# A change to a kernel

A Trainium2 kernel in raw Bass. Each change is traced through the code before it is run; then its result is given, and at the end why.

## The inputs

From the reference program:

~~~python
kernel_name = 'mk_rec_standalone_d1_rec_r8_a6d737'
_drawn_inputs = setup_inputs
def setup_inputs(seed: int=0):
    np.random.seed(seed)
    _w = jnp.asarray
    def _rec_inputs():
        import jax
        import jax.numpy as jnp
        _rk = jax.random.key(seed)
        r_x = -0.000112629 + 1.00026 * jax.random.normal(jax.random.fold_in(_rk, 1), (1024, 50, 300), jnp.float32)
        r_label_embedding = -1.64977e-06 + 0.999867 * jax.random.normal(jax.random.fold_in(_rk, 2), (1024, 200, 300), jnp.float32)
        return (r_x, r_label_embedding)
    r_x, r_label_embedding = _rec_inputs()
    def _L0_rec_setup():
        import jax, jax.numpy as jnp
        import numpy as np
        E, U, C, T, N, B, K = (300, 300, 4, 8, 50, 512, 200)
        P = E * (E - 1) // 2
        PAD = jnp.float32(-2 ** 32 + 1)
        def _attn_pool(x, mask, w_a, b_a, w_b):
            score = jnp.exp((x @ w_a + b_a) @ w_b)
            score = jnp.where(mask == 0, PAD, score)
            p = jax.nn.softmax(score, axis=1)
            return jnp.einsum('bne,bn->be', x, p[..., 0])
        key = jax.random.key(seed)
        ks = jax.random.split(key, 20)
        s = 0.02
        return {'x': jax.random.normal(ks[0], (B, N, E), jnp.float32), 'label_embedding': jax.random.normal(ks[1], (B, K, U), jnp.float32), 'w1': jax.random.normal(ks[2], (E, T), jnp.float32) * s, 'b1': jnp.zeros((T,), jnp.float32), 'w2': jax.random.normal(ks[3], (T, 1), jnp.float32) * s, 'w3': jax.random.normal(ks[4], (E, T), jnp.float32) * s, 'b3': jnp.zeros((T,), jnp.float32), 'w4': jax.random.normal(ks[5], (T, 1), jnp.float32) * s, 'w5': jax.random.normal(ks[6], (2 * E, E), jnp.float32) * s, 'b5': jnp.zeros((E,), jnp.float32), 'w6': jax.random.normal(ks[7], (E, E), jnp.float32) * s, 'b6': jnp.zeros((E,), jnp.float32), 'w7': jax.random.normal(ks[8], (P, E), jnp.float32) * s, 'b7': jnp.zeros((E,), jnp.float32), 'w8': jax.random.normal(ks[9], (2 * E, U), jnp.float32) * s, 'b8': jnp.zeros((U,), jnp.float32), 'v': jax.random.uniform(ks[10], (E, C), jnp.float32)}
    _L0_rec_all = _L0_rec_setup()
    _L0_rec_in = {k: v for k, v in _L0_rec_all.items() if k in ('w1', 'b1', 'w2', 'w3', 'b3', 'w4', 'w5', 'b5', 'w6', 'b6', 'w7', 'b7', 'w8', 'b8', 'v')}
    del _L0_rec_all
    return {'r_x': r_x, 'r_label_embedding': r_label_embedding, 'L0_rec_w1': _L0_rec_in['w1'], 'L0_rec_b1': _L0_rec_in['b1'], 'L0_rec_w2': _L0_rec_in['w2'], 'L0_rec_w3': _L0_rec_in['w3'], 'L0_rec_b3': _L0_rec_in['b3'], 'L0_rec_w4': _L0_rec_in['w4'], 'L0_rec_w5': _L0_rec_in['w5'], 'L0_rec_b5': _L0_rec_in['b5'], 'L0_rec_w6': _L0_rec_in['w6'], 'L0_rec_b6': _L0_rec_in['b6'], 'L0_rec_w7': _L0_rec_in['w7'], 'L0_rec_b7': _L0_rec_in['b7'], 'L0_rec_w8': _L0_rec_in['w8'], 'L0_rec_b8': _L0_rec_in['b8'], 'L0_rec_v': _L0_rec_in['v']}
def setup_inputs(seed=0):
    import zlib
    import numpy as np
    out = dict(_drawn_inputs(seed))
    spreads = {'L0_rec_b1': (0.0, 0.8),
     'L0_rec_b3': (0.0, 0.8),
     'L0_rec_b5': (0.0, 0.1),
     'L0_rec_b6': (0.0, 0.1),
     'L0_rec_b7': (0.0, 0.1),
     'L0_rec_b8': (0.0, 0.1)}
    factors = {'L0_rec_w1': 8.0, 'L0_rec_w2': 8.0, 'L0_rec_w3': 8.0, 'L0_rec_w4': 8.0}
    for name, (base, spread) in spreads.items():
        noise = np.random.default_rng([zlib.crc32(name.encode()), seed]).standard_normal(out[name].shape)
        drawn = base * np.exp(spread * noise) if base else spread * noise
        out[name] = jnp.asarray(drawn.astype(out[name].dtype))
    for name, factor in factors.items():
        out[name] = (out[name] * factor).astype(out[name].dtype)
    return out
~~~

## The kernel

This version passes the check below.

~~~python
from contextlib import ExitStack
import concourse.bass as bass
import numpy as np
from concourse import mybir
F32 = mybir.dt.float32
U32 = mybir.dt.uint32
BF16 = mybir.dt.bfloat16
ALU = mybir.AluOpType
ACT = mybir.ActivationFunctionType
AX = mybir.AxisListType
P = 128
E = 300
PAD = float(-2 ** 32 + 1)
REST = E - 2 * P
QUAD = 4
CUSTOM = (4, 4, 1)
def unit_table():
    units, buf = [], 0
    for k in range(16):
        first = 1 if k == 0 else 0
        units.append(("A", buf, first, QUAD - first))
        units.append(("B", buf, 0, QUAD))
        buf += 1
    for k in range(16):
        units.append(("B", buf, 0, QUAD if k < 15 else QUAD - 1))
        units.append(("A", buf, 0, QUAD))
        buf += 1
    for k in range(11):
        units.append(("A", buf, 0, QUAD))
        units.append(("B", buf, 0, QUAD))
        buf += 1
    for n in CUSTOM:
        units.append(("own", buf, 0, n))
        buf += 2
    return units, buf
def tile_rows():
    p = np.arange(P)
    base = {"A": p, "B": P + p}
    units, _ = unit_table()
    tiles = []
    for left, buf, j0, n in units:
        for j in range(j0, j0 + n):
            if left == "own":
                break
            if buf < 16:
                right = (p + QUAD * buf + j) % P
            elif buf < 32:
                right = P + (p + QUAD * (buf - 16) + j + 1) % P
            else:
                right = 2 * P + (p + QUAD * (buf - 32) + j) % REST
            tiles.append((base[left], right))
    half = np.concatenate([np.arange(64), P + np.arange(64)])
    tiles.append((half, half + 64))
    for i in range(7):
        q = p % REST
        tiles.append((2 * P + q, 2 * P + (q + 3 * i + 1 + p // REST) % REST))
    left, right = np.full(P, -1), np.full(P, -1)
    for r in range(4):
        for j in range(7):
            left[7 * r + j] = 2 * P + 40 + r
            right[7 * r + j] = 2 * P + (40 + r + 3 * j + 3) % REST
    left[28:50], right[28:50] = 2 * P + np.arange(22), 2 * P + np.arange(22) + 22
    tiles.append((left, right))
    return np.array([t[0] for t in tiles]), np.array([t[1] for t in tiles])
LAST_ROWS = 50
UNITS, BUFS = unit_table()
NU = len(UNITS)
NT = sum(u[3] for u in UNITS)
UNIT_TILE = [sum(u[3] for u in UNITS[:k]) for k in range(NU + 1)]
def rec_kernel(nc, x, label, w13, w24, w5, w6, w8, bcols, b8, w7p, vleft, vright, out):
    B, N, _ = x.shape
    K = label.shape[1]
    HID = w24.shape[0]
    VC = vleft.shape[1] // NT
    CHUNKS = [(c * P, min(P, E - c * P)) for c in range((E + P - 1) // P)]
    NCH = len(CHUNKS)
    NBT = B // P
    GB = 2
    G = NBT // GB
    L = GB * P
    NS = 2 * NBT
    GS = 2 * GB
    FOLD = 8
    UB = P // FOLD
    M = 2 * UB
    PARTS = P // 2 // UB
    TM, LEFT = N // FOLD, N % FOLD
    T = TM + 1
    TT = PARTS * T
    CUTS = [(0, T)] if T <= 7 else [(0, 7), (7, T)]
    CHUNK = [(j, t0, t1) for j in range(PARTS) for t0, t1 in CUTS]
    XT = max(t1 - t0 for _, t0, t1 in CHUNK)
    XCH = len(CHUNK)
    XROWS = 2 * TT
    XSLOTS = 6
    ROUNDS = [1 << k for k in range(FOLD.bit_length() - 1)]
    LR = 5
    LC = K // LR
    LSLOTS = 5
    SSLOTS = 3
    CSLOTS = 4
    WSLOTS = 3
    WUNITS = 2
    NWB = (NU + WUNITS - 1) // WUNITS
    AHEAD = 2
    WCOLS = WUNITS * QUAD * E
    HEAD_ROWS = 7
    X_UNTIL = 68
    LABEL_FROM = 8
    ctx = ExitStack()
    with ctx:
        def sb(name, shape, dt=F32):
            return ctx.enter_context(nc.sbuf_tensor(name, shape, dt))
        def sem(name):
            return ctx.enter_context(nc.semaphore(name))
        xring = sb("xring", [P, XSLOTS, XT, E])
        lring = sb("lring", [P, LSLOTS, LR, E])
        wring = sb("wring", [P, WSLOTS, WCOLS])
        sring = sb("sring", [P, SSLOTS, QUAD * L])
        cring = sb("cring", [P, CSLOTS, QUAD * L])
        hT = sb("hT", [P, 2, NCH, L])
        f6T = sb("f6T", [P, NCH, L])
        poolT = sb("poolT", [P, NCH, 2, L])
        flat = sb("flat", [P, 2, E])
        flat7 = sb("flat7", [P, GB, E])
        f7T = sb("f7T", [P, GB, NCH, P])
        wts = sb("wts", [P, TT, 2, UB])
        out8 = sb("out8", [P, 2 * GB, E])
        score = sb("score", [P, GB, K])
        w5sb = sb("w5sb", [P, 2 * NCH, E])
        w6sb = sb("w6sb", [P, NCH, E])
        w8sb = sb("w8sb", [P, 2 * NCH, E])
        ubc = sb("ubc", [P, 2, E + 1])
        onehot = sb("onehot", [P, UB])
        both = sb("both", [P, 2, UB])
        headmask = sb("headmask", [P, 2])
        den = sb("den", [P, 2, 2])
        denjunk = sb("denjunk", [P, 2])
        ident = sb("ident", [P, P])
        ones = sb("ones", [1, P])
        brow = sb("brow", [1, E])
        bcol = sb("bcol", [P, 3, NCH])
        gcol = sb("gcol", [P, NT])
        small = sb("small", [P, 3, 2, 3 * TT + 3 * PARTS])
        junk = sb("junk", [P, 2, 2, E], BF16)
        absjunk = sb("absjunk", [P, 2, E], BF16)
        absum = sb("absum", [P, 3, TT])
        masked = sb("masked", [P, 3, TT])
        padv = sb("padv", [P, 1])
        tick = sb("tick", [P, 1])
        w1T = sb("w1T", [HID, 2, E + 1])
        w2sb = sb("w2sb", [HID, 2])
        w2bc = sb("w2bc", [HID, 2, P])
        scratch = wring[:].rearrange("p s c -> p (s c)")
        vl, vr, vp = (scratch[:, k * NT * VC:(k + 1) * NT * VC] for k in range(3))
        A_ROWS, B_ROWS = P + 64, P + 65
        C_ROWS = P + REST - 1
        hrows = [nc.dram_tensor(f"hrows{k}", [A_ROWS + B_ROWS + C_ROWS, L], F32, kind="Internal").ap()
                 for k in range(2)]
        A0, B0, C0 = 0, A_ROWS, A_ROWS + B_ROWS
        bank = [ctx.enter_context(nc.psum_tensor(f"bank{k}", [P, 512], F32)) for k in range(8)]
        acc, pooled, side = bank[0:4], bank[4:6], bank[6:8]
        setup_in = sem("setup_in")
        v_in = sem("v_in")
        w_in = sem("w_in")
        consts = sem("consts")
        vconsts = sem("vconsts")
        set_mm = sem("set_mm")
        u_ready = sem("u_ready")
        g_ready = sem("g_ready")
        x_in = [sem(f"x_in{k}") for k in range(XSLOTS)]
        l_in = [sem(f"l_in{k}") for k in range(LSLOTS)]
        s_in = [sem(f"s_in{k}") for k in range(SSLOTS)]
        w7_in = [sem(f"w7_in{k}") for k in range(WSLOTS)]
        dots_done = sem("dots_done")
        abs_done = sem("abs_done")
        exp_done = sem("exp_done")
        link = sem("link")
        max_done = sem("max_done")
        prob_raw = sem("prob_raw")
        den_done = sem("den_done")
        wts_done = sem("wts_done")
        x_used = sem("x_used")
        pool_out = sem("pool_out")
        side_mm = sem("side_mm")
        side_ev = sem("side_ev")
        h_ready = sem("h_ready")
        h_stored = sem("h_stored")
        c_ready = sem("c_ready")
        c_used = sem("c_used")
        w7_ready = sem("w7_ready")
        f7_out = sem("f7_out")
        out8_ready = sem("out8_ready")
        l_used = sem("l_used")
        out_stored = [sem(f"out_stored{k}") for k in range(2)]
        dots = [small[:, k, :, 0:TT] for k in range(3)]
        expo = [small[:, k, :, TT:2 * TT] for k in range(3)]
        prob = [small[:, k, :, 2 * TT:3 * TT] for k in range(3)]
        maxi = [small[:, k, :, 3 * TT:3 * TT + PARTS] for k in range(3)]
        maxo = [small[:, k, :, 3 * TT + PARTS:3 * TT + 2 * PARTS] for k in range(3)]
        part = [small[:, k, :, 3 * TT + 2 * PARTS:3 * TT + 3 * PARTS] for k in range(3)]
        by_part = lambda a: a.rearrange("p h (j t) -> p h j t", t=T)
        x_v = x.rearrange("(s b) n e -> s b n e", b=UB)
        label_v = label.rearrange("(m p) (c r) e -> m p c r e", p=P, r=LR)
        out_v = out.rearrange("(m p) k -> m p k", p=P)
        TAIL_STEPS = GB * LC
        ROWS = [(c, t, hd) for c, (_, t0, t1) in enumerate(CHUNK) for t in range(t0, t1) for hd in range(2)]
        def x_landed(n):
            loads = lambda m: 1 + LEFT if CHUNK[m % XCH][2] == T else 1
            return 16 * sum(loads(m) for m in range(n % XSLOTS, n + 1, XSLOTS))
        def x_rows_by(ph, u):
            if ph == -1:
                return min((u + 1) * HEAD_ROWS, GS * XROWS)
            if ph >= G - 1:
                return 0
            return GS * XROWS * min(u + 1, X_UNTIL) // X_UNTIL
        x_row_counts = [x_rows_by(0, u) - (x_rows_by(0, u - 1) if u else 0) for u in range(NU)]
        def label_level(with_x):
            rows = [x_row_counts[u] if with_x else 0 for u in range(NU)]
            level = 0.0
            while sum(max(0.0, level - rows[u]) for u in range(LABEL_FROM, NU)) < GB * K:
                level += 0.01
            share = [max(0.0, level - rows[u]) if u >= LABEL_FROM else 0.0 for u in range(NU)]
            return [min(GB * K, int(sum(share[:u + 1]) + 0.5)) for u in range(NU - 1)] + [GB * K]
        label_done = {True: label_level(True), False: label_level(False)}
        def labels_by(ph, u):
            if ph < 1 or u < 0:
                return 0
            return min((u + 1) * LR, GB * K) if ph == G else label_done[ph < G - 1][u]
        def x_end(ph, s):
            u = 0
            while x_rows_by(ph, u) < (s + 1) * XROWS:
                u += 1
            return u
        def after_half(ph, u, head, late):
            if ph >= G - 1:
                return []
            back = head if ph == -1 else late
            return [s for s in range(GS) if x_end(ph, s) + back == u]
        def last_step(ph):
            return {-1: x_end(-1, GS - 1) + 7, G: TAIL_STEPS}.get(ph, NU)
        EXP, SOFT, MAX, WEIGH = (0, 0), (1, 1), (1, 1), (2, 2)
        POOL, DEN, POOL_OUT = (2, 3), (3, 4), (3, 4)
        TURN, TURN_OUT = (4, 5), (4, 6)
        MIX, MIX_OUT = (5, 7), (5, 8)
        X_LOAD = (3, 4)
        F7_OUT, F7_TURN, F7_TURNED, OUT8, OUT8_OUT = 1, 1, 2, 3, 4
        F6, F6_OUT = 10, 11
        block = ctx.enter_context(nc.Block())
        @block.sync
        def _(sp):
            def rows_in(dst, src, s):
                full = E // P
                sp.dma_start(dst[:, 0:full, :], src[0:full * P, :].rearrange("(c p) n -> p c n", p=P)).then_inc(s, 16)
                sp.dma_start(dst[0:E - full * P, full, :], src[full * P:E, :]).then_inc(s, 16)
            def x_load(n, main=True, left=True):
                j, t0, t1 = CHUNK[n % XCH]
                src, slot, s = x_v[n // XCH * PARTS + j], xring[:, n % XSLOTS], x_in[n % XSLOTS]
                if main:
                    rows = src[:, 0:FOLD * TM, :].rearrange("b (f t) e -> b f (t e)", f=FOLD)
                    z = min(t1, TM)
                    sp.dma_start(slot[:, 0:z - t0, :].rearrange("p t e -> p (t e)"),
                                 rows[:, :, t0 * E:z * E]).then_inc(s, 16)
                if left and t1 == T:
                    for f in range(LEFT):
                        sp.dma_start(slot[f:P:FOLD, TM - t0, :], src[:, FOLD * TM + f, :]).then_inc(s, 16)
            def l_load(n):
                sp.dma_start(lring[:, n % LSLOTS], label_v[n // LC, :, n % LC]).then_inc(l_in[n % LSLOTS], 16)
            def turned(g, row, pitch, rows, tiles):
                return bass.AP(hrows[g % 2].tensor, row * L, [[L, rows], [pitch * L, tiles], [1, L]])
            def s_load(n):
                g, buf = n // BUFS, n % BUFS
                slot, s = sring[:, n % SSLOTS], s_in[n % SSLOTS]
                if buf == 0:
                    sp.wait_ge(h_stored, 16 * 8 * (g + 1))
                if buf < 43:
                    row = (A0 + QUAD * buf if buf < 16 else B0 + QUAD * (buf - 16) + 1 if buf < 32
                           else C0 + QUAD * (buf - 32))
                    src = bass.AP(hrows[g % 2].tensor, row * L, [[L, P], [1, QUAD * L]])
                    sp.dma_start(slot, src).then_inc(s, 16)
                    return
                tiles = slot.rearrange("p (j l) -> p j l", l=L)
                own, left = (buf - 43) // 2, (buf - 43) % 2
                if own < 2:
                    j0 = 1 - own
                    if own == 0:
                        half = 0 if left else 64
                        sp.dma_start(tiles[0:64, 0, :], hrows[g % 2][A0 + half:A0 + half + 64]).then_inc(s, 16)
                        sp.dma_start(tiles[64:P, 0, :], hrows[g % 2][B0 + half:B0 + half + 64]).then_inc(s, 16)
                    i0, ni = (0, 3) if own == 0 else (3, 4)
                    for k, (r0, r1) in enumerate(((0, REST), (REST, 2 * REST), (2 * REST, P))):
                        src = turned(g, C0, 0, r1 - r0, ni) if left else turned(g, C0 + 3 * i0 + 1 + k, 3, r1 - r0, ni)
                        sp.dma_start(tiles[r0:r1, j0:j0 + ni, :], src).then_inc(s, 16)
                else:
                    for r in range(4):
                        pitch = 0 if left else 3 * L
                        row = C0 + 40 + r + (0 if left else 3)
                        src = bass.AP(hrows[g % 2].tensor, row * L, [[pitch, 7], [1, L]])
                        sp.dma_start(tiles[7 * r:7 * r + 7, 0, :], src).then_inc(s, 16)
                    row = C0 + (0 if left else 22)
                    sp.dma_start(tiles[28:LAST_ROWS, 0, :], hrows[g % 2][row:row + 22]).then_inc(s, 16)
            sp.dma_start(w1T[:], w13.rearrange("h (k e) -> h k e", k=2)).then_inc(setup_in, 16)
            sp.dma_start(w2sb[:], w24).then_inc(setup_in, 16)
            for n in range(XSLOTS):
                x_load(n, left=False)
            sp.wait_ge(vconsts, 1)
            for n in range(XSLOTS):
                x_load(n, main=False)
            rows_in(w5sb[:, 0:NCH], w5[0:E, :], w_in)
            rows_in(w5sb[:, NCH:2 * NCH], w5[E:2 * E, :], w_in)
            rows_in(w6sb, w6, w_in)
            rows_in(w8sb[:, 0:NCH], w8[0:E, :], w_in)
            rows_in(w8sb[:, NCH:2 * NCH], w8[E:2 * E, :], w_in)
            sp.dma_start(brow[:], b8.rearrange("(o e) -> o e", o=1)).then_inc(w_in, 16)
            sp.dma_start(bcol[:].rearrange("p k c -> p (k c)"), bcols).then_inc(w_in, 16)
            for ph in range(-1, G + 1):
                if ph == 0:
                    for n in range(SSLOTS):
                        s_load(n)
                    for n in range(LSLOTS):
                        l_load(n)
                for u in range(last_step(ph)):
                    if 0 <= ph < G:
                        done = [b for b in range(BUFS) if u == (2 * b + 1 if b < 43 else 86 + (b - 43) // 2)]
                        for b in done:
                            n = ph * BUFS + b + SSLOTS
                            if n < G * BUFS:
                                sp.wait_ge(c_ready, ph * NU + u + 1)
                                s_load(n)
                    l0 = max(0, ph - 1) * GB * LC
                    for n in range(l0 + labels_by(ph, u - 1) // LR, l0 + labels_by(ph, u) // LR):
                        if n + LSLOTS < NBT * LC:
                            sp.wait_ge(l_used, n + 1)
                            l_load(n + LSLOTS)
                    for s in after_half(ph, u, *X_LOAD):
                        sp.wait_ge(x_used, (ph + 1) * GS + s + 1)
                        for c in range(XCH):
                            n = ((ph + 1) * GS + s) * XCH + c
                            if n + XSLOTS < NS * XCH:
                                x_load(n + XSLOTS)
        @block.gpsimd
        def _(pool):
            ki = [0]
            def step(ins):
                ki[0] += 1
                ins.then_inc(consts, 1)
                pool.wait_ge(consts, ki[0])
            step(nc.gpsimd.memset(ident[:], 0.0))
            step(nc.gpsimd.affine_select(out=ident[:], in_=ident[:], compare_op=ALU.not_equal, fill=1.0,
                                         base=0, pattern=[[-1, P]], channel_multiplier=1))
            def rows_out(g):
                pool.wait_ge(h_ready, 3 * (g + 1))
                h, dst = hT[:, g % 2], hrows[g % 2]
                pool.dma_start(dst[A0:A0 + P], h[:, 0, :]).then_inc(h_stored, 16)
                pool.dma_start(dst[A0 + P:A0 + A_ROWS], h[0:A_ROWS - P, 0, :]).then_inc(h_stored, 16)
                pool.dma_start(dst[B0:B0 + P], h[:, 1, :]).then_inc(h_stored, 16)
                pool.dma_start(dst[B0 + P:B0 + B_ROWS], h[0:B_ROWS - P, 1, :]).then_inc(h_stored, 16)
                for r in range(0, C_ROWS, REST):
                    n = min(REST, C_ROWS - r)
                    pool.dma_start(dst[C0 + r:C0 + r + n], h[0:n, 2, :]).then_inc(h_stored, 16)
            def scores_out(m):
                pool.wait_ge(l_used, (m + 1) * LC)
                pool.dma_start(out_v[m], score[:, m % GB, :]).then_inc(out_stored[m % GB], 16)
            rows_out(0)
            for g in range(1, G):
                if g >= 2:
                    scores_out((g - 2) * GB)
                rows_out(g)
                if g >= 2:
                    for b in range(1, GB):
                        scores_out((g - 2) * GB + b)
            for m in range((G - 2) * GB, NBT):
                scores_out(m)
            for b in range(GB):
                pool.wait_ge(out_stored[b], 16 * G)
        @block.tensor
        def _(pe):
            ops = [0]
            def side_bank():
                ops[0] += 1
                if ops[0] > 2:
                    pe.wait_ge(side_ev, ops[0] - 2)
                return side[(ops[0] - 1) % 2]
            def turn(src):
                dst = side_bank()
                for c, (o, n) in enumerate(CHUNKS):
                    mm = pe.transpose(dst[0:n, c * P:(c + 1) * P], src[:, o:o + n], ident[:])
                mm.then_inc(side_mm, 1)
            def pool_rows(s):
                if s >= 2:
                    pe.wait_ge(pool_out, s - 1)
                pe.wait_ge(wts_done, 2 * (s + 1))
                dst = pooled[s % 2]
                for t in range(T):
                    for j in range(PARTS):
                        c = next(c for c in range(XCH) if CHUNK[c][0] == j and CHUNK[c][1] <= t < CHUNK[c][2])
                        pe.matmul(dst[j * M:(j + 1) * M, 0:E], wts[:, j * T + t].rearrange("p h b -> p (h b)"),
                                  xring[:, (s * XCH + c) % XSLOTS, t - CHUNK[c][1], :], start=(t == 0), stop=(t == T - 1))
                for j in range(PARTS):
                    mm = pe.matmul(dst[j * M:(j + 1) * M, E:E + 2], both[:].rearrange("p h b -> p (h b)"),
                                   part[s % 3][:, :, j], start=True, stop=True)
                mm.then_inc(x_used, 1)
            def mix(g):
                pe.wait_ge(w_in, 16 * 12)
                pe.wait_ge(side_ev, ops[0])
                for o, n in CHUNKS:
                    dst = side_bank()
                    for q in range(2 * NCH):
                        nk = CHUNKS[q % NCH][1]
                        mm = pe.matmul(dst[0:n, 0:L], w5sb[0:nk, q, o:o + n], poolT[0:nk, q % NCH, q // NCH, :],
                                       start=(q == 0), stop=(q == 2 * NCH - 1))
                    mm.then_inc(side_mm, 1)
            def linear(g):
                pe.wait_ge(h_ready, 3 * (g + 1))
                for o, n in CHUNKS:
                    dst = side_bank()
                    for c, (_, nk) in enumerate(CHUNKS):
                        mm = pe.matmul(dst[0:n, 0:L], w6sb[0:nk, c, o:o + n], hT[0:nk, g % 2, c, :],
                                       start=(c == 0), stop=(c == NCH - 1))
                    mm.then_inc(side_mm, 1)
            def unit(g, u):
                _, _, j0, n = UNITS[u]
                k = g * NU + u
                if u == 0 and g >= 2:
                    pe.wait_ge(f7_out, (g - 1) * GB)
                pe.wait_ge(c_ready, k + 1)
                pe.wait_ge(w7_ready, k + 1)
                first = UNIT_TILE[u - u % WUNITS]
                for j in range(n):
                    t = UNIT_TILE[u] + j
                    rows = P if t < NT - 1 else LAST_ROWS
                    w = wring[0:rows, (g * NWB + u // WUNITS) % WSLOTS, (t - first) * E:(t - first + 1) * E]
                    for b in range(GB):
                        lhs = cring[0:rows, k % CSLOTS, (j0 + j) * L + b * P:(j0 + j) * L + (b + 1) * P]
                        mm = pe.matmul(acc[(g * GB + b) % 4][:, 0:E], lhs, w, start=(t == 0), stop=(t == NT - 1))
                mm.then_inc(c_used, 1)
            def last_layer(m):
                dst, b = side_bank(), m % GB
                pe.matmul(dst[:, 0:E], ones[:], brow[:], start=True, stop=False)
                for c, (_, n) in enumerate(CHUNKS):
                    pe.matmul(dst[:, 0:E], f6T[0:n, c, b * P:(b + 1) * P], w8sb[0:n, c, :], start=False, stop=False)
                for c, (_, n) in enumerate(CHUNKS):
                    mm = pe.matmul(dst[:, 0:E], f7T[0:n, b, c, :], w8sb[0:n, NCH + c, :],
                                   start=False, stop=(c == NCH - 1))
                mm.then_inc(side_mm, 1)
            pe.wait_ge(setup_in, 32)
            pe.wait_ge(vconsts, 4)
            for hd in range(2):
                pe.matmul(side[hd][:, 0:E + 1], w2bc[:, hd, :], w1T[:, hd, :],
                          start=True, stop=True).then_inc(set_mm, 1)
            pe.wait_ge(consts, 2)
            pe.wait_ge(u_ready, 2)
            pe.wait_ge(vconsts, 7)
            for ph in range(-1, G + 1):
                for u in range(last_step(ph)):
                    if 0 <= ph < G:
                        unit(ph, u)
                    for s in after_half(ph, u, *POOL):
                        pool_rows((ph + 1) * GS + s)
                    for s in after_half(ph, u, *TURN):
                        pe.wait_ge(pool_out, (ph + 1) * GS + s + 1)
                        turn(flat[:, s % 2, :])
                    if GS - 1 in after_half(ph, u, *MIX):
                        mix(ph + 1)
                    if ph >= 1 and u == F7_TURN:
                        for b in range(GB):
                            pe.wait_ge(f7_out, (ph - 1) * GB + b + 1)
                            turn(flat7[:, b, :])
                    if ph >= 1 and u == OUT8:
                        pe.wait_ge(side_ev, ops[0])
                        for b in range(GB):
                            last_layer((ph - 1) * GB + b)
                    if 0 <= ph < G and u == F6:
                        linear(ph)
        @block.scalar
        def _(act):
            ops = [0]
            def side_bank():
                ops[0] += 1
                act.wait_ge(side_mm, ops[0])
                return side[(ops[0] - 1) % 2]
            def cp(dst, src):
                return nc.scalar.activation(dst, src, ACT.Copy)
            def biased(dst, src, col):
                return nc.scalar.activation(dst, src, ACT.Identity, bias=col)
            def absolute(s, q):
                c, t, _ = ROWS[2 * q]
                n, k = s * XCH + c, s * TT + q
                at = CHUNK[c][0] * T + t
                if t == CHUNK[c][1]:
                    act.wait_ge(x_in[n % XSLOTS], x_landed(n))
                if k >= 2:
                    act.wait_ge(abs_done, k - 1)
                nc.scalar.activation(absjunk[:, k % 2, :], xring[:, n % XSLOTS, t - CHUNK[c][1], :], ACT.Abs,
                                     accum_out=absum[:, s % 3, at:at + 1]).then_inc(abs_done, 1)
            def exps(s):
                act.wait_ge(dots_done, TT * (s + 1))
                for hd in range(2):
                    ins = nc.scalar.activation(expo[s % 3][:, hd, :], dots[s % 3][:, hd, :], ACT.Exp,
                                               bias=ubc[:, hd, E:E + 1])
                ins.then_inc(exp_done, 1)
            def softexp(s):
                k = s % 3
                act.wait_ge(max_done, s + 1)
                nc.scalar.activation(prob[k], expo[k], ACT.Exp).then_inc(prob_raw, 1)
            def pools_out(s):
                act.wait_ge(den_done, 2 * (s + 1))
                nc.scalar.activation(flat[:, s % 2, :], pooled[s % 2][:, 0:E], ACT.Copy,
                                     scale=den[:, s % 2, 1:2]).then_inc(pool_out, 1)
            def pools_turned(s):
                src, b = side_bank(), s % GS * (P // 2)
                for c, (_, n) in enumerate(CHUNKS):
                    ins = cp(poolT[0:n, c, :, b:b + P // 2].rearrange("p h (j u) -> p h j u", u=UB),
                             src[0:n, c * P:(c + 1) * P].rearrange("p (j h u) -> p h j u", h=2, u=UB))
                ins.then_inc(side_ev, 1)
            def features_out(g):
                for c, (_, n) in enumerate(CHUNKS):
                    src = side_bank()
                    biased(hT[0:n, g % 2, c, :], src[0:n, 0:L], bcol[0:n, 0, c:c + 1]).then_inc(side_ev, 1)
                    act.wait_ge(side_ev, ops[0])
                    act.sem_inc(h_ready, 1)
            def linear_out():
                for c, (_, n) in enumerate(CHUNKS):
                    src = side_bank()
                    biased(f6T[0:n, c, :], src[0:n, 0:L], bcol[0:n, 1, c:c + 1]).then_inc(side_ev, 1)
            def f7_turned(b):
                src = side_bank()
                for c, (_, n) in enumerate(CHUNKS):
                    ins = biased(f7T[0:n, b, c, :], src[0:n, c * P:(c + 1) * P], bcol[0:n, 2, c:c + 1])
                ins.then_inc(side_ev, 1)
            def w7_load(n):
                g, k = n // NWB, n % NWB
                a, z = UNIT_TILE[k * WUNITS] * E, UNIT_TILE[min((k + 1) * WUNITS, NU)] * E
                if n >= WSLOTS:
                    before = n - WSLOTS
                    act.wait_ge(c_used, before // NWB * NU + min((before % NWB + 1) * WUNITS, NU))
                act.dma_start(wring[:, n % WSLOTS, 0:z - a], w7p[:, a:z]).then_inc(w7_in[n % WSLOTS], 16)
            def w7_scale(k):
                g, u = k // NU, k % NU
                n = g * NWB + u // WUNITS
                first = UNIT_TILE[u - u % WUNITS]
                if u % WUNITS == 0:
                    act.wait_ge(w7_in[n % WSLOTS], 16 * (n // WSLOTS + 1))
                for t in range(UNIT_TILE[u], UNIT_TILE[u + 1]):
                    w = wring[:, n % WSLOTS, (t - first) * E:(t - first + 1) * E]
                    ins = nc.scalar.activation(w, w, ACT.Copy, scale=gcol[:, t:t + 1])
                ins.then_inc(w7_ready, 1)
            act.dma_start(vl, vleft).then_inc(v_in, 16)
            act.dma_start(vr, vright).then_inc(v_in, 16)
            act.wait_ge(u_ready, 2)
            for ph in range(-1, G + 1):
                if ph == 0:
                    act.wait_ge(g_ready, 2)
                    for n in range(2):
                        w7_load(n)
                    for k in range(AHEAD):
                        w7_scale(k)
                for u in range(last_step(ph)):
                    rows0 = x_rows_by(ph, u - 1) if u else 0
                    for q in range((rows0 + 1) // 2, (x_rows_by(ph, u) + 1) // 2):
                        absolute((ph + 1) * GS + q // TT, q % TT)
                    for s in after_half(ph, u, *EXP):
                        exps((ph + 1) * GS + s)
                    for s in after_half(ph, u, *SOFT):
                        softexp((ph + 1) * GS + s)
                    if 0 <= ph < G:
                        if u % WUNITS == 0 and ph * NWB + u // WUNITS + 2 < G * NWB:
                            w7_load(ph * NWB + u // WUNITS + 2)
                        if ph * NU + u + AHEAD < G * NU:
                            w7_scale(ph * NU + u + AHEAD)
                    for s in after_half(ph, u, *POOL_OUT):
                        pools_out((ph + 1) * GS + s)
                    for s in after_half(ph, u, *TURN_OUT):
                        pools_turned((ph + 1) * GS + s)
                    if GS - 1 in after_half(ph, u, *MIX_OUT):
                        act.wait_ge(w_in, 16 * 12)
                        features_out(ph + 1)
                    if ph >= 1 and u == F7_OUT:
                        act.wait_ge(c_used, ph * NU)
                        for b in range(GB):
                            m = (ph - 1) * GB + b
                            cp(flat7[:, b, :], acc[m % 4][:, 0:E]).then_inc(f7_out, 1)
                    if ph >= 1 and u == F7_TURNED:
                        for b in range(GB):
                            f7_turned(b)
                    if ph >= 1 and u == OUT8_OUT:
                        for b in range(GB):
                            m = (ph - 1) * GB + b
                            src = side_bank()
                            if m >= 2 * GB:
                                act.wait_ge(l_used, (m - 2 * GB + 1) * LC)
                            cp(out8[:, m % (2 * GB), :], src[:, 0:E]).then_inc(side_ev, 1)
                            act.wait_ge(side_ev, ops[0])
                            act.sem_inc(out8_ready, 1)
                    if 0 <= ph < G and u == F6_OUT:
                        linear_out()
        @block.vector
        def _(dve):
            nc.vector.memset(xring[:, :, TM - CUTS[-1][0], :], 0.0).then_inc(vconsts, 1)
            nc.vector.memset(ones[:], 1.0).then_inc(vconsts, 1)
            nc.vector.memset(padv[:], PAD).then_inc(vconsts, 1)
            dve.wait_ge(setup_in, 32)
            nc.vector.tensor_copy(w2bc[:], w2sb[:].unsqueeze(2).to_broadcast([HID, 2, P])).then_inc(vconsts, 1)
            for hd in range(2):
                dve.wait_ge(set_mm, hd + 1)
                nc.vector.tensor_copy(ubc[:, hd, :], side[hd][:, 0:E + 1]).then_inc(u_ready, 1)
            dve.wait_ge(v_in, 32)
            nc.vector.tensor_tensor(vp, vl, vr, ALU.mult).then_inc(g_ready, 1)
            dve.wait_ge(g_ready, 1)
            nc.vector.tensor_reduce(gcol[:], vp.rearrange("p (t c) -> p t c", c=VC), AX.X, ALU.add).then_inc(g_ready, 1)
            dve.wait_ge(u_ready, 2)
            dve.wait_ge(consts, 2)
            nc.vector.tensor_reduce(onehot[:], ident[:].rearrange("p (u f) -> p u f", f=FOLD), AX.X,
                                    ALU.add).then_inc(vconsts, 1)
            nc.vector.tensor_reduce(headmask[:], ident[:].rearrange("p (j h u) -> p h j u", h=2, u=UB), AX.XY,
                                    ALU.add).then_inc(vconsts, 1)
            dve.wait_ge(vconsts, 6)
            nc.vector.tensor_copy(both[:], onehot[:].unsqueeze(1).to_broadcast([P, 2, UB])).then_inc(vconsts, 1)
            dve.wait_ge(vconsts, 7)
            def score_row(s, r):
                c, t, hd = ROWS[r]
                at = CHUNK[c][0] * T + t
                n = s * XCH + c
                if t == CHUNK[c][1] and hd == 0:
                    dve.wait_ge(x_in[n % XSLOTS], x_landed(n))
                k = s * TT + r // 2
                if r % 2 == 0 and k >= 2:
                    dve.wait_ge(dots_done, k - 1)
                ins = nc.vector.scalar_tensor_tensor(
                    out=junk[:, k % 2, r % 2, :], in0=xring[:, n % XSLOTS, t - CHUNK[c][1], :], scalar=1.0,
                    in1=ubc[:, hd, 0:E], op0=ALU.mult, op1=ALU.mult, accum_out=dots[s % 3][:, hd, at:at + 1])
                if r % 2 == 1:
                    ins.then_inc(dots_done, 1)
            LINKS = 3 + 2 * len(ROUNDS)
            def linked(ins, n, j):
                ins.then_inc(link, 1)
                dve.wait_ge(link, n * LINKS + j)
            def carry():
                nc.vector.memset(tick[:], 0.0)
            def maxima(n):
                k = n % 3
                dve.wait_ge(exp_done, n + 1)
                dve.wait_ge(abs_done, (n + 1) * TT)
                linked(nc.vector.tensor_scalar(masked[:, k, :], absum[:, k, :], 0.0, None, ALU.is_equal), n, 1)
                carry()
                for hd in range(2):
                    ins = nc.vector.copy_predicated(expo[k][:, hd, :], masked[:, k, :].bitcast(U32),
                                                    padv[:].to_broadcast([P, TT]))
                linked(ins, n, 2)
                linked(nc.vector.tensor_reduce(maxi[k], by_part(expo[k]), AX.X, ALU.max), n, 3)
                carry()
                for i, d in enumerate(ROUNDS):
                    linked(nc.vector.stream_shuffle(maxo[k], maxi[k], [q ^ d for q in range(32)]), n, 4 + 2 * i)
                    linked(nc.vector.tensor_tensor(maxi[k], maxi[k], maxo[k], ALU.max), n, 5 + 2 * i)
                nc.vector.tensor_tensor(by_part(expo[k]), by_part(expo[k]),
                                        maxi[k].unsqueeze(3).to_broadcast([P, 2, PARTS, T]),
                                        ALU.subtract).then_inc(max_done, 1)
            def weights(n):
                k = n % 3
                dve.wait_ge(prob_raw, n + 1)
                if n >= 1:
                    dve.wait_ge(x_used, n)
                nc.vector.tensor_tensor(
                    wts[:], prob[k].rearrange("p h t -> p t h").unsqueeze(3).to_broadcast([P, TT, 2, UB]),
                    onehot[:].unsqueeze(1).unsqueeze(1).to_broadcast([P, TT, 2, UB]), ALU.mult).then_inc(wts_done, 1)
                nc.vector.tensor_reduce(part[k], by_part(prob[k]), AX.X, ALU.add).then_inc(wts_done, 1)
            def denominators(n):
                dve.wait_ge(x_used, n + 1)
                nc.vector.scalar_tensor_tensor(
                    out=denjunk[:], in0=pooled[n % 2][:, E:E + 2], scalar=1.0, in1=headmask[:], op0=ALU.mult,
                    op1=ALU.mult, accum_out=den[:, n % 2, 0:1]).then_inc(den_done, 1)
                dve.wait_ge(den_done, 2 * n + 1)
                nc.vector.reciprocal(den[:, n % 2, 1:2], den[:, n % 2, 0:1]).then_inc(den_done, 1)
            def products(g, u):
                left, buf, j0, n = UNITS[u]
                k, nb = g * NU + u, g * BUFS + buf
                rows = P if u < NU - 1 else LAST_ROWS
                if u == 0:
                    dve.wait_ge(h_ready, 3 * (g + 1))
                dve.wait_ge(s_in[nb % SSLOTS], 16 * landed(g, buf))
                if left == "own":
                    dve.wait_ge(s_in[(nb + 1) % SSLOTS], 16 * landed(g, buf + 1))
                if k >= CSLOTS:
                    dve.wait_ge(c_used, k - CSLOTS + 1)
                cut = lambda a: a[0:rows, j0 * L:(j0 + n) * L].rearrange("p (j l) -> p j l", l=L)
                if left == "own":
                    in0 = cut(sring[:, (nb + 1) % SSLOTS])
                else:
                    in0 = hT[0:rows, g % 2, "AB".index(left), :].unsqueeze(1).to_broadcast([rows, n, L])
                nc.vector.tensor_tensor(cut(cring[:, k % CSLOTS]), in0, cut(sring[:, nb % SSLOTS]),
                                        ALU.mult).then_inc(c_ready, 1)
            def loads_of(buf):
                return 1 if buf < 43 else (5, 5, 3, 3, 5, 5)[buf - 43]
            def landed(g, buf):
                n = g * BUFS + buf
                return sum(loads_of(k % BUFS) for k in range(n % SSLOTS, n + 1, SSLOTS))
            def label_row(m, q):
                n, r = m * LC + q // LR, q % LR
                if q == 0:
                    dve.wait_ge(out8_ready, m + 1)
                    if m >= GB:
                        dve.wait_ge(out_stored[m % GB], 16 * (m // GB))
                if r == 0:
                    dve.wait_ge(l_in[n % LSLOTS], 16 * (n // LSLOTS + 1))
                row_in = lring[:, n % LSLOTS, r, :]
                ins = nc.vector.scalar_tensor_tensor(
                    out=row_in, in0=row_in, scalar=1.0, in1=out8[:, m % (2 * GB), :], op0=ALU.mult, op1=ALU.mult,
                    accum_out=score[:, m % GB, q:q + 1])
                if r == LR - 1:
                    ins.then_inc(l_used, 1)
            for ph in range(-1, G + 1):
                for u in range(last_step(ph)):
                    if 0 <= ph < G:
                        products(ph, u)
                    for r in range(x_rows_by(ph, u - 1) if u else 0, x_rows_by(ph, u)):
                        score_row((ph + 1) * GS + r // XROWS, r % XROWS)
                    for q in range(labels_by(ph, u - 1), labels_by(ph, u)):
                        label_row((ph - 1) * GB + q // K, q % K)
                    for s in after_half(ph, u, *MAX):
                        maxima((ph + 1) * GS + s)
                    for s in after_half(ph, u, *WEIGH):
                        weights((ph + 1) * GS + s)
                    for s in after_half(ph, u, *DEN):
                        denominators((ph + 1) * GS + s)
def kernel(**inputs):
    import concourse.bacc as bacc
    from concourse.bass_utils import run_bass_kernel_spmd
    given = {name: np.asarray(a) for name, a in inputs.items()}
    par = lambda name: given["L0_rec_" + name]
    left, right = tile_rows()
    lo, hi = np.minimum(left, right), np.maximum(left, right)
    full = left >= 0
    pair = np.where(full, lo * (E - 1) - lo * (lo - 1) // 2 + hi - lo - 1, 0)
    assert np.array_equal(np.sort(pair[full]), np.arange(E * (E - 1) // 2))
    def by_row(a, index):
        taken = a[np.where(full, index, 0)]
        taken[~full] = 0
        return np.ascontiguousarray(taken.transpose(1, 0, 2).reshape(P, -1))
    def cols(b):
        padded = np.zeros((3 * P,), b.dtype)
        padded[:E] = b
        return padded.reshape(3, P).T
    arrays = {
        "x": given["r_x"],
        "label": given["r_label_embedding"],
        "w13": np.concatenate([par("w1").T, par("b1")[:, None], par("w3").T, par("b3")[:, None]], 1),
        "w24": np.concatenate([par("w2"), par("w4")], 1),
        "w5": par("w5"),
        "w6": par("w6"),
        "w8": par("w8"),
        "bcols": np.concatenate([cols(par("b5")), cols(par("b6")), cols(par("b7"))], 1),
        "b8": par("b8"),
        "w7p": by_row(par("w7"), pair),
        "vleft": by_row(par("v"), left),
        "vright": by_row(par("v"), right),
    }
    arrays = {f"in_{name}": np.ascontiguousarray(a) for name, a in arrays.items()}
    nc = bacc.Bacc("TRN2", target_bir_lowering=False, num_devices=1)
    args = [nc.dram_tensor(name, a.shape, mybir.dt.from_np(a.dtype), kind="ExternalInput").ap()
            for name, a in arrays.items()]
    users, labels = given["r_label_embedding"].shape[:2]
    args.append(nc.dram_tensor("scores", (users, labels), F32, kind="ExternalOutput").ap())
    rec_kernel(nc, *args)
    r = run_bass_kernel_spmd(nc, [arrays], core_ids=[0])
    return r.results[0]["scores"]
~~~

## The check

Each version is built for the chip and then run in the instruction-level simulator with its race detector on. The run must end, and the outputs must be finite and agree with the reference within bounds. A version can fail by a data race, a semaphore race, a deadlock, NaN or inf, wrong values, a read of memory that it has not written, or a refusal by the build. The simulator fills memory that was never written with NaN and refuses most reads of bytes that still belong to an earlier tile.

## Change 1, to the kernel above

~~~diff
--- before.py
+++ after.py
@@ -80,7 +80,7 @@
     L = GB * P
     NS = 2 * NBT
     GS = 2 * GB
-    FOLD = 8
+    FOLD = 4
     UB = P // FOLD
     M = 2 * UB
     PARTS = P // 2 // UB
@@ -104,7 +104,7 @@
     NWB = (NU + WUNITS - 1) // WUNITS
     AHEAD = 2
     WCOLS = WUNITS * QUAD * E
-    HEAD_ROWS = 7
+    HEAD_ROWS = 8
     X_UNTIL = 68
     LABEL_FROM = 8
     ctx = ExitStack()
@@ -596,7 +596,7 @@
                         linear_out()
         @block.vector
         def _(dve):
-            nc.vector.memset(xring[:, :, TM - CUTS[-1][0], :], 0.0).then_inc(vconsts, 1)
+            nc.vector.memset(xring[:, len(CUTS) - 1::len(CUTS), TM - CUTS[-1][0], :], 0.0).then_inc(vconsts, 1)
             nc.vector.memset(ones[:], 1.0).then_inc(vconsts, 1)
             nc.vector.memset(padv[:], PAD).then_inc(vconsts, 1)
             dve.wait_ge(setup_in, 32)
~~~

### Trace

1. The hunks.
   - `FOLD` 8→4 changes UB 16→32, M 32→64, PARTS 4→2, TM 6→12 and T 7→13. TT goes 28→26, XROWS 56→52, and ROUNDS becomes [1,2]. LEFT stays 2 and XCH stays 4. CUTS becomes [(0,7),(7,13)], so CHUNK = (0,0,7),(0,7,13),(1,0,7),(1,7,13).
   - `HEAD_ROWS` 7→8 alters the schedule of phase -1.
   - The `xring` memset covers slots 1,3,5, row 12-7=5.

2. Loads. An even chunk writes rows 0..6. An odd chunk has z=12, so it writes rows 0..4, then `slot[f:P:FOLD, TM - t0, :]` writes row 5 on partitions f, f+4, ... for f=0,1 from x rows 48 and 49. Partitions with f=2,3 of row 5 need the zero. XSLOTS=6 is even and n parity equals chunk parity, so odd chunks always sit in slots 1,3,5. Does the memset race with the early main loads? In odd slots they touch rows 0..4 only, and even slots are not memset. The left loads follow `sp.wait_ge(vconsts, 1)`. Row 6 of odd slots is never read. Closed.

3. Counts in `x_landed`: `CHUNK[m % XCH][2] == T` gives 48 per odd load and 16 per even load. Slot 1 takes n=1,7,13, all odd, so n=7 waits for 96. A refill of slot n follows `x_used`, so no later increment can stand in for it. The last n is 63 against 16*4=64 chunks.

4. Head schedule: 208 rows at 8 per step. `x_end` gives 6,12,19,25; `last_step` is 32, and MIX_OUT falls at 30, inside the loop. Can the ring deadlock? Before `x_used(s)` arrives, half s+1 has only chunks c=0,1, which are 14+12=26 rows. Weights run at end+2, after that step's rows:
   - u=8: 72-52=20 rows.
   - u=14: 120-104=16.
   - u=21: 176-156=20.

   All stay below 26. At u=9 rows reach 28, but the weights were already issued, PE pooled at u=8, and SP refills at u=9 with no wait on later vector work. Closed.

5. Main phases: 208*(u+1)//68 ends at 16,33,50,67. Weights at u=18 find 58 rows, 6 into the next half; the refill at u=20 finds 64, 12 in. Row counts may be odd, but `absolute` rounds up to whole q and may only run ahead. `label_level` recomputes shares, and SP and DVE use the same `labels_by`, ending at 400. The label ring still refills in completion order.

6. Partition fold: p=4b+f. `onehot` reduces over f=4, giving p//4==u. Shuffles by XOR 1 and 2 cover the group of four. LINKS=3+4=7, and the last link index is 5+2=7, so the waits match.

7. Pooling. `dst[j * M:(j + 1) * M]` is partitions 0..63 or 64..127, with 64 weight columns at start 0 or 64. The Trainium skill's PSUM page says `first_mm` clears bank × written quadrants: j=0 clears quadrants 0,1 and j=1 clears 2,3, so the interleaved groups do not disturb each other. The later E:E+2 matmul clears bits, not data, after the row sums are complete. `headmask` picks (p//32)%2, matching row j*64+h*32+u.

8. Turning: `pools_turned` splits 128 columns as j=2,h=2,u=32 into 64 users at s%4*64; x block index s*2+j gives users s*64+j*32+u. These agree. `flat` is reused two halves later, at least 12 head steps on, while `pools_turned(s)` waits on `side_mm` at end+4. `dots`, `prob`, `part` and `absum` keep three slots, ordered by `exp_done`, `max_done` and `x_used`.

9. Padding: row 5 zeros give `absum`=0 at t=12 for f=2,3, masked to PAD. Genuine rows are 48+2=50. Summation order over N does not matter beyond rounding.

10. Space in 4-byte words per partition:
    - rings: 12600+7500+7200+3072+4096=34468
    - hT, f6T, poolT, flat, flat7, f7T: 5808, sum 40276
    - wts 1664, out8 1200, score 400, weights 4500: 48040
    - ubc 602, onehot/both 96, headmask/den/denjunk 8, ident/ones 256, brow 300, bcol 9, gcol 351: 49662
    - small 504, junks 900, absum/masked 156, padv/tick 2, w1T/w2sb/w2bc 860: 52084

    That is 208336 bytes against 212992 (224-16 KiB), leaving 4656. About 40 tensors rounded up by under 32 bytes each add less than 1300. It fits.

11. Operand shapes: the `wts` product still has three free dims, now 26×2×32; the main load of an even chunk is [128, 2100] from 32×4×2100, the same form as before. The strided memset has dims 3×300. Nothing leaves its tensor.

12. Weighing: no fault is found. The riskiest access is the padding row in odd slots, closed by the parity of 6 slots with two chunks per part and by `vconsts`. Next is head ring pressure, closed by 20<26 rows. The forecast is a pass, with a small remainder for space and unseen builder rules.

Verdict before the run: it passes the check (chance of passing: 90 in 100).

### Result

The version passed the check. It also gave the right result on a Trainium2 chip.

## Why change 1 passed

A near version failed with a data race:

~~~text
RaceCondition: Single-core race (core 0)
WRITE(xring) without proper synchronization with prior op WRITE(xring) which is DVE instruction #1, but this WRITE is only synchronized with DVE instructions through #0. The current op is SDMA packets on HWDGE queue of SP (qSPDynamicHW) engines 0,1,2,3,4,5,6,7,8,9,10,11,12,13,14,15 (#2 on engine 0).
Prior Instruction I-8895 : DVE Memset out=[dt.float32@xring_set+1500:[[12600, 128], [2100, 6], [1, 300]]] mode=Const constant=0  update:S[vconsts]++1
[cut]
~~~

From that version to this one:

~~~diff
--- before.py
+++ after.py
@@ -597,5 +597,5 @@
         @block.vector
         def _(dve):
-            nc.vector.memset(xring[:, :, TM - CUTS[-1][0], :], 0.0).then_inc(vconsts, 1)
+            nc.vector.memset(xring[:, len(CUTS) - 1::len(CUTS), TM - CUTS[-1][0], :], 0.0).then_inc(vconsts, 1)
             nc.vector.memset(ones[:], 1.0).then_inc(vconsts, 1)
             nc.vector.memset(padv[:], PAD).then_inc(vconsts, 1)
~~~

The riskiest place is `xring` row `TM - CUTS[-1][0]`, zeroed by Vector while SP's first main loads run with no wait. With `FOLD = 4` that row is 12-7 = 5. Even chunks (t 0 to 7) load rows 0..6 and so cover row 5. Odd chunks have z = 12 and load rows 0..4. Six slots and two chunks per part keep odd chunks in slots 1, 3 and 5, so `len(CUTS) - 1::len(CUTS)` zeroes only rows that no unordered load touches. The left loads into row 5 follow `sp.wait_ge(vconsts, 1)`.

The near version kept `xring[:, :, ...]`. Its message prints that memset at offset 1500 = 5×300 with 6 slots of stride 2100, so slots 0, 2 and 4 were included. The unordered write is an SP DMA, likely the main load of an even chunk such as n = 0; the message does not name the chunk. Under `FOLD = 8` there was one cut: the row was 6 and main loads filled rows 0..5, so the same memset was disjoint from them.

The deciding rule comes from the message: a Vector write and a DMA write to the same bytes need a synchronization between them. The code supplies the disjointness. The chip run of this version gave the right result; the near version on a chip is not run.

The trace in hindsight. Step 2 decided it: odd slots receive only rows 0..4 before the wait, and even slots are not memset. Recounted, the ring margins (20, 16 and 20 rows against 26), the 7 links and the 52084 words (208336 bytes) hold. The allowance in step 10 for rounding each tensor is a guess; the successful build settles that the tensors fit. The run also settles the doubt about unseen builder rules and the ring pressure of step 4.

To carry over. When a fold or cut changes the shape of a ring slot, recompute for each slot which rows the early loads write, and check that an unordered memset of padding names only rows outside them.
